# A change to a kernel

A Trainium2 kernel in raw Bass. Each change is traced through the code before it is run; then its result is given, and at the end why.

## The inputs

The reference program's inputs, by name, type and shape:

~~~text
L0_attn_hidden_states: float32 [8, 256, 256]
L0_attn_Wi: float32 [256, 256]
L0_attn_Wf: float32 [256, 256]
L0_attn_Wg: float32 [256, 256]
L0_attn_g_norm_weight: float32 [256]
L0_attn_Wo: float32 [256, 256]
L0_ffn_gate_w: float32 [8, 256]
L0_ffn_router_bias: float32 [8]
L0_ffn_W1: float32 [8, 256, 176]
L0_ffn_W3: float32 [8, 256, 176]
L0_ffn_W2: float32 [8, 176, 256]
L0_ffn_sw1: float32 [352, 256]
L0_ffn_sw3: float32 [352, 256]
L0_ffn_sw2: float32 [256, 352]
L1_attn_Wq: float32 [256, 256]
L1_attn_bq: float32 [256]
L1_attn_Wk: float32 [256, 256]
L1_attn_bk: float32 [256]
L1_attn_Wv: float32 [256, 256]
L1_attn_bv: float32 [256]
L1_attn_Wo: float32 [256, 256]
L1_attn_bo: float32 [256]
L1_ffn_gate_w: float32 [256, 16]
L1_ffn_expert_bias: float32 [16]
L1_ffn_shared_gate_w: float32 [256, 128]
L1_ffn_shared_up_w: float32 [256, 128]
L1_ffn_shared_down_w: float32 [128, 256]
L1_ffn_experts_gate_up: float32 [16, 256, 256]
L1_ffn_experts_down: float32 [16, 128, 256]
~~~

## The kernel

This version passes the check below. Parts that the changes do not touch are left out, as marked.

~~~python
import numpy as np
import concourse.bass as bass
from concourse import mybir
from contextlib import ExitStack
F32 = mybir.dt.float32
F16 = mybir.dt.float16
I32 = mybir.dt.int32
U32 = mybir.dt.uint32
ALU = mybir.AluOpType
ACT = mybir.ActivationFunctionType
AX = mybir.AxisListType
P = 128
HALF = P // 2
D = 256
KD = D // P
LINE = 16
ROW = D + LINE
TOKEN, OWNER = D, D + 1
R = 8
SPACE = 2048 + P
B, S = 8, 256
BT = S // P
T = B * S
NTT = T // P
GT = 4
NG = NTT // GT
GW = GT * P
EPS = 1e-5
HEADS = 4
HD = D // HEADS
SCORE_SCALE = 0.5
BIG = 1.0e30
def turns(tiles, q):
    return len(range(q, tiles, R))
def rows_due(m, j, q):
    return turns(j + 1, q) + sum(1 for i in range(q, j + 1, R) if i >= m.FULL)
def list_chunks(m):
# ... lines 38 to 46 stand in the diff
        self.TILES = self.FULL + experts
        parts = -(-hidden // P)
        assert hidden % parts == 0
# ... lines 50 to 56 stand in the diff
    ctx = ExitStack()
    with ctx:
        def sb(name, shape, dt=F32):
            return ctx.enter_context(nc.sbuf_tensor(name, shape, dt))
        def sem(name):
            return ctx.enter_context(nc.semaphore(name))
        X = sb("X", [P, NTT, D])
        XT = sb("XT", [P, KD, T])
        XN = sb("XN", [P, NTT, ROW])
        Y2 = sb("Y2", [P, NTT, D])
        ident = sb("ident", [P, P])
        ones = sb("ones", [P, P])
        ones16 = sb("ones16", [P, P], F16)
        before16 = sb("before16", [P, P], F16)
        iota = sb("iota", [P, P])
        tokens16 = sb("tokens16", [P, NTT], F16)
        tokens = sb("tokens", [P, NTT])
        lane_of = sb("lane_of", [P, 1])
        past_first = sb("past_first", [P, MAXE])
        spare = sb("spare", [P, MOE1.TILES])
        region = sb("region", [P, MAXE])
# ... lines 78 to 80 left out
        w13_at = sb("w13", [P, KD * MOE1.E * 2 * MOE1.H])
        w2_at = sb("w2", [P, MOE1.E * D])
        LAYERS = {}
        for n, m in (("f0", MOE0), ("f1", MOE1)):
            w2 = w2_at[:, :].rearrange("p (k e d) -> p k e d", k=len(m.KH), e=m.E)
            LAYERS[n] = dict(
# ... lines 87 to 89 left out
                w13=w13_at[:, 0:KD * m.E * 2 * m.H].rearrange("p (k e h) -> p k e h", k=KD, e=m.E),
                w2=[w2[0:kp, k] for k, kp in enumerate(m.KH)],
                s1=sb(n + "_s1", [P, KD, m.SH]),
                s3=sb(n + "_s3", [P, KD, m.SH]),
                s2=sb(n + "_s2", [P, len(m.KS), D]),
            )
        hw = {n: sb("h_" + n, [P, KD, D]) for n in ("wf", "wi", "wg", "wo")}
        hnorm = sb("h_norm", [P, KD])
        aw = {n: sb("a_" + n, [P, KD, D]) for n in ("wq", "wk", "wv", "wo")}
        abq = sb("a_bq", [P, KD])
        abk = sb("a_bk", [P, KD])
        abv = sb("a_bv", [P, D])
        abo = sb("a_bo", [P, D])
# ... lines 103 to 112 left out
        class Carve:
            def __init__(self):
                self.at = 0
            def __call__(self, *shape, dt=F32, parts=P):
# ... lines 117 to 122 left out
                assert self.at <= ARENA, self.at
# ... lines 124 to 142 left out
        f_carry = [c(MAXE) for _ in range(2)]
# ... lines 144 to 160 left out
        f_diag = c(3, HALF)
        f_spread = c(2, HALF)
        f_fixed = c(2, MAXE)
        f_lane = c(2, 48)
        f_off = c(48)
        f_mine = c(4)
        f_dest = c(4)
        f_eid = c(2, 48, dt=I32)
        f_start = c(3, 48, dt=I32)
        f_moved = c(2, MAXE)
        f_list1 = c(2)
        f_diag1 = c(2, 8)
        f_end = c(MAXE, dt=I32)
        tiles_at = c.at
        xs = c(R, ROW)
        xsT = [c(KD, P) for _ in range(2)]
        sg = [c(176) for _ in range(2)]
        hh = [c(176) for _ in range(2)]
        hT = [c(2, P) for _ in range(2)]
        ys = [c(D) for _ in range(R)]
        f_rows = c(48, dt=I32)
# ... lines 182 to 187 stand in the diff
        g_si = [c(GW) for _ in range(KD)]
        g_t1 = [c(GW) for _ in range(KD)]
        g_o = [c(GW) for _ in range(KD)]
        g_so = [c(GW) for _ in range(KD)]
        g_sq = c(2, KD, GW)
        g_gw = [c(GW) for _ in range(KD)]
        g_rows = c(P)
        g_ms = c(NTT)
        g_rms = c(NTT)
        g_t = c(2, KD, GW)
        c = Carve()
        c.at = tiles_at
        qT = c(2, KD, S)
        kT = c(2, KD, S)
        vv = c(2, BT, D)
        pm = [c(2, S) for _ in range(2)]
        pT = [c(2, S) for _ in range(2)]
        fT = c(2, KD, S)
        mx = [c(2) for _ in range(2)]
        nm = [c(2) for _ in range(2)]
        sm = [c(2) for _ in range(2)]
        ri = [c(2) for _ in range(2)]
        bank = [ctx.enter_context(nc.psum_tensor(f"bank{i}", [P, 512], F32)) for i in range(8)]
        x_rows = nc.dram_tensor("slot_rows", (MAXE * SPACE, ROW), F32, kind="Internal").ap()
        y_slots = nc.dram_tensor("result_slots", (MOE1.TILES * P, D), F32, kind="Internal").ap()
        y_rows = {n: nc.dram_tensor(n + "_result_rows", (2 * T + L["m"].TILES * P, D), F32, kind="Internal").ap()
# ... lines 214 to 216 left out
        order = [("const", [(ident, a["ident"]), (ones, a["ones"]), (ones16, a["ones16"]),
                            (before16, a["before16"]), (iota, a["iota"]),
                            (tokens16, a["tokens16"]), (spare, a["spare"])])]
        for n in ("f0", "h", "f1", "a"):
            if n in LAYERS:
# ... lines 222 to 226 left out
                for k, kp in enumerate(L["m"].KH):
                    w2.append((L["w2"][k], a[n + "_w2"][k0:k0 + kp]))
                    k0 += kp
# ... lines 230 to 237 left out
        def load_now(eng, name):
            for dst, src in dict(order)[name]:
                full = dst[tuple(slice(None) for _ in dst.shape)]
# ... lines 241 to 248 left out
        class Count:
            def __init__(self, of, start):
                self.sem, self.start = of, start
# ... lines 252 to 263 left out
        UNITS = [(0, 2), (2, 4), (4, 6), (6, 8), (8, 12), (12, 16)]
        def stage(number, kind, prev):
            nd = BY_DVE[kind]
            copies = 2 * NG
            totals = dict(stats=NTT, aggr=NG, stdev=NG, rstd=NG, xn_dve=NG * nd, xn_act=NG * (GT - nd),
                          xT_psum=copies, xT=copies)
# ... lines 270 to 275 left out
            if mixes:
                m = LAYERS[kind]["m"]
                nk, tiles = len(m.KS), m.TILES
                totals |= dict(combined1=NTT, slotted=NG, rl_psum=NG, rl_copied=NG, lg_psum=NG, scored=NG,
                               route=ROUTE_STEPS + 3 * (tiles // 4) + (FIRST_STEPS if m.FIRST else 0), both=NG, carried=NG, pos_psum=NG, listed=1, list_psum=1, experts=1, starts=1,
                               up=NG * nk, silu=NG * nk, hid=NG * nk, down=NTT, shared_added=NTT)
# ... lines 282 to 284 left out
                totals |= {k: tiles for k in ("r_xT_psum", "r_xT", "r_up", "r_silu", "r_hid", "r_hT_psum",
                                              "r_hT", "r_down", "r_y")}
                if m.FIRST:
                    totals |= dict(first_listed=1, first_psum=1, first_starts=1, first_experts=1)
                lists = dict(rows_out=[16 * 2 * GT * (NG - 1), 16 * 2 * GT], row_in=[16 * rows_due(m, tiles - 1, q) for q in range(R)], y_out=[16 * turns(tiles, q) for q in range(R)],
# ... lines 290 to 315 left out
        def scores_bank(s, g):
            return bank[0][:, P:] if early(s) and g < EARLY else bank[7][:, :]
        TRANSPOSED_AT = {0: 1, 2: 2, 3: 3}
        def ripe(b, c):
            h = 2 * b + c - 6
            return (h // 4, h % 4) if h >= 0 else (-1, 0)
        out_stored = sem("out_stored")
        def normalised(eng, s, g, t):
            nd = s["nd"]
            if t < nd:
                eng.wait_ge(*s["xn_dve"](nd * g + t + 1))
            else:
                eng.wait_ge(*s["xn_act"]((GT - nd) * g + t - nd + 1))
        HELD = {"f0": 2, "f1": 2}
        HELD_UP = {len(MOE0.KS): 11, len(MOE1.KS): 2}
        def down_bank(s, g, half):
            held = g - HELD[s["kind"]]
            if s["kind"] == "f1":
                return bank[((2, 4), (6, 7), (6, 7), (4, 5))[g][half]]
            return bank[(6, 7)[half] if held < 0 or held % 2 == 0 else (4, 5)[half]]
        def gate_bank(g, k, c):
# ... lines 337 to 342 stand in the diff
            return bank[6][:, 0:2 * LAYERS[s["kind"]]["m"].FIRST]
        def known(j):
            return isinstance(j, int)
        def after(j, n):
            return not known(j) or j >= n
        def sequences(body):
            for b in range(B):
                body(b, b % 2)
        def before(b, c):
            return (b, c - 1) if c else (b - 1, KD - 1)
        block = ctx.enter_context(nc.Block())
        @block.sync
        def _(sp):
            x_dram = a["x"].rearrange("(g t p) d -> g p t d", g=NG, p=P)
            def load_x(g):
                sp.dma_start(X[:, g * GT:(g + 1) * GT, :], x_dram[g]).then_inc(x_in[g], 16)
            load_x(0)
            load_now(sp, "const")
            sp.wait_ge(zeros_set, 1)
            load_x(1)
            sp.wait_ge(routers_set, len(LAYERS))
# ... lines 364 to 371 left out
            for n, s in enumerate(stages):
                if not s["mixes"]:
                    continue
                tiles = LAYERS[s["kind"]]["m"].TILES
                E = LAYERS[s["kind"]]["m"].E
                if s["prev"] is None:
                    sp.wait_ge(*s["ends"](1))
                    _, ends = nc.values_load_multi_w_load_instructions(
# ... lines 380 to 385 left out
                def starts(which, first, n, at):
                    _, got = nc.values_load_multi_w_load_instructions(
                        f_start[0:1, which, first:first + n], engines=(mybir.EngineType.SP,), min_val=0,
                        max_val=E * SPACE - P,
                        skip_runtime_bounds_check_because="the vector engine has limited them to the regions")
                    for k in range(n):
                        rows[which][first + k] = got[k]
                def load_rows(j):
                    q = j % R
# ... lines 395 to 403 left out
                    if m.FIRST and j == m.FULL:
# ... lines 405 to 407 left out
                    if j >= R:
                        sp.wait_ge(*s["r_xT_psum"](j - R + 1))
                        if j % 4 == 0:
                            sp.wait_ge(*s["dest"]((j - R) // 4 + 1))
                    if j < m.FULL:
                        sp.dma_start(xs[:, q, :], x_rows[bass.ds(rows[0][j], P), :]).then_inc(s["row_in"][q].sem, 16)
                    else:
                        e = j - m.FULL
                        kept = x_rows[bass.ds(rows[2][e], HALF), :] if m.FIRST else x_rows[e * SPACE:e * SPACE + HALF, :]
                        sp.dma_start(xs[HALF:P, q, :], kept).then_inc(s["row_in"][q].sem, 16)
                        sp.dma_start(xs[0:HALF, q, :], x_rows[bass.ds(rows[1][e], HALF), :]
# ... lines 419 to 422 left out
                for q in range(R):
                    sp.wait_ge(*s["y_out"][q](16 * turns(tiles, q)))
                first = y_rows[s["kind"]][0:T, :].rearrange("(u t p) d -> u p t d", t=2, p=P)
                second = y_rows[s["kind"]][T:2 * T, :].rearrange("(u t p) d -> u p t d", t=2, p=P)
                for u in range(2 * NG):
                    sp.dma_start(XN[:, 2 * u:2 * u + 2, 0:D], first[u]).then_inc(s["y_in"][u].sem, 16)
# ... lines 429 to 443 left out
        def _(pool):
# ... lines 445 to 451 left out
            def in_turn(s, g, t):
                if early(s) and g == 0:
                    pool.wait_ge(*s["prev"]["s_psum"](12 + t))
                elif s["kind"] == "f0":
# ... lines 456 to 459 left out
                    elif g == 3 and t == 2:
                        pool.wait_ge(*s["down"](GT))
# ... lines 462 to 466 left out
            for n, s in enumerate(stages):
                if not s["mixes"]:
                    continue
                tiles = LAYERS[s["kind"]]["m"].TILES
# ... lines 471 to 480 left out
                for j in range(tiles):
                    if j % 4 == 0:
                        pool.wait_ge(*s["dest"](j // 4 + 1))
                    pool.wait_ge(*s["r_y"](j + 1))
                    scatter(y_rows[s["kind"]], f_rows[:, j:j + 1], ys[j % R], s["y_out"][j % R])
                follows = stages[n + 1] if n + 1 < len(stages) else None
                if follows and follows["kind"] == "a":
                    for b in range(B):
# ... lines 489 to 491 left out
                        pool.tensor_tensor(X[:, span, :], X[:, span, :], abo[:, :].unsqueeze(1).broadcast_to((P, BT, D)),
                                           ALU.add).then_inc(follows["bo"].sem, 1)
        @block.scalar
        def _(act):
# ... lines 496 to 501 left out
            def normalise(s, g):
                act.wait_ge(*s["shift"](g + 1))
                for i in range(GT * g + s["nd"], GT * (g + 1)):
                    act.activation(XN[:, i, 0:D], X[:, i, :], ACT.Identity, scale=rs[:, i:i + 1],
                                   bias=shift[:, i:i + 1]).then_inc(s["xn_act"].sem, 1)
            def unit_stdev(s, n):
                first, end = UNITS[n]
                act.wait_ge(*s["aggr"](n + 1))
                act.activation(sd[:, first:end], mv[:, first:end, 1], ACT.Sqrt, bias=epsc[:, :]).then_inc(s["stdev"].sem, 1)
            def unit_normalise(s, n):
                act.wait_ge(*s["shift"](n + 1))
                for i in range(*UNITS[n]):
                    act.activation(XN[:, i, 0:D], X[:, i, :], ACT.Identity, scale=rs[:, i:i + 1],
                                   bias=shift[:, i:i + 1]).then_inc(s["xn_act"].sem, 1)
            def copy_pair(s, g, h, b):
                act.wait_ge(*s["xT_psum"](2 * g + h + 1))
                at = (GT * g + 2 * h) * P
                act.activation(XT[:, :, at:at + 2 * P], bank[b][:, :].rearrange("p (k n) -> p k n", k=KD),
                               ACT.Copy).then_inc(s["xT"].sem, 1)
# ... lines 521 to 523 left out
            def logits(s, g):
                act.wait_ge(*s["rl_psum"](g + 1))
                act.activation(lgT, logits_bank(s, g)[:, 0:P], ACT.Copy).then_inc(s["rl_copied"].sem, 1)
# ... lines 527 to 532 left out
            def mixture(s):
# ... lines 534 to 536 left out
                def shared_silu(n):
                    kp = m.KS[n % nk]
                    act.wait_ge(*s["up"](n + 1))
                    if n >= 2:
                        act.wait_ge(*s["hid"](n - 1))
                    act.activation(f_sg[n % 2][0:kp, :], bank[2 + n % 2][0:kp, :], ACT.Silu).then_inc(s["silu"].sem, 1)
                if not early(s):
                    stdev(s, 0)
                    normalise(s, 0)
                for g in range(EARLY if early(s) else 0, NG):
                    if not (early(s) and g == EARLY):
                        copy_pairs(s, g, (0, 1))
                    if g and nk > 1:
                        shared_silu(2 * g - 2)
                        shared_silu(2 * g - 1)
                    if g == 0 and nk > 1:
                        stdev(s, g + 1)
                    logits(s, g)
                    if nk == 1 and not early(s):
                        score(s, g)
                    if g + 1 < NG and not (g == 0 and nk > 1):
                        stdev(s, g + 1)
                    if nk > 1 or early(s):
                        score(s, g)
                    if g + 1 < NG:
                        normalise(s, g + 1)
                    if nk == 1:
                        for n in beside_choice(g):
                            shared_silu(n)
# ... lines 566 to 612 stand in the diff
                def forget(g):
                    for c in range(KD):
                        n = KD * g + c
                        act.wait_ge(*s["f_psum"](n + 1))
                        if g:
                            act.wait_ge(*s["scan"](n - KD + 1))
                        act.activation(g_keep[c], gate_bank(g, 0, c)[:, :], ACT.Sigmoid).then_inc(s["keep"].sem, 1)
                        act.activation(g_in[c], gate_bank(g, 0, c)[:, :], ACT.Sigmoid, scale=-1.0).then_inc(s["in_"].sem, 1)
                def squares(g):
                    act.wait_ge(*s["ms_psum"](g + 1))
                    if g:
                        act.wait_ge(*s["ms_back"](g))
                    act.activation(g_rows, bank[1][:, 0:P], ACT.Copy).then_inc(s["ms_rows"].sem, 1)
                def inputs(g):
                    for c in range(KD):
                        act.wait_ge(*s["i_psum"](KD * g + c + 1))
                        act.activation(g_si[c], gate_bank(g, 1, c)[:, :], ACT.Silu).then_inc(s["si"].sem, 1)
                def gate(g, c):
                    n = KD * g + c
                    act.wait_ge(*s["g_psum"](n + 1))
                    if g >= 2:
# ... lines 634 to 637 left out
                    act.activation(g_gw[c], gate_bank(g, 2, c)[:, :], ACT.Copy, scale=hnorm[:, c:c + 1]).then_inc(s["gw"].sem, 1)
                def output(g):
                    for c in range(KD):
# ... lines 641 to 644 left out
                        act.activation(g_so[c], g_o[c], ACT.Silu).then_inc(s["so"].sem, 1)
                def mean_squares(g):
                    act.wait_ge(*s["ms_back"](g + 1))
                    act.activation(g_ms[:, GT * g:GT * (g + 1)], bank[1][:, P:2 * P].rearrange("p (t q) -> p t q", q=Q)[:, :, 0],
                                   ACT.Sqrt, scale=1.0 / D, bias=epsc[:, :]).then_inc(s["ms"].sem, 1)
# ... lines 650 to 673 left out
            def attention(s):
# ... lines 675 to 695 left out
                def copy_pT(b, c):
# ... lines 697 to 699 left out
                    act.activation(pT[0], bank[4][:, :].rearrange("p (k n) -> p k n", k=2),
                                   ACT.Copy).then_inc(s["pT0"].sem, 1)
                def features(b, c, side):
                    act.wait_ge(*s["f_psum"](KD * b + c + 1))
                    act.activation(fT[:, side, c, :], bank[6][:, c * S:(c + 1) * S], ACT.Copy).then_inc(s["fT"].sem, 1)
# ... lines 705 to 757 left out
        def _(pe):
            loaded(pe, "const")
            def keep_busy(n, b):
                for _ in range(n):
                    pe.transpose(bank[b][:, 0:P], ident[:, :], ident[:, :])
            def transpose_pair(s, g, h, b):
                for t in (2 * h, 2 * h + 1):
                    normalised(pe, s, g, t)
                    for k in range(KD):
                        at = k * 2 * P + t % 2 * P
                        last = pe.transpose(bank[b][:, at:at + P], XN[:, GT * g + t, k * P:(k + 1) * P], ident[:, :])
                last.then_inc(s["xT_psum"].sem, 1)
            def transpose_pairs(s, g, banks):
                for h in range(2):
                    if g:
                        pe.wait_ge(*s["xT"](2 * (g - 1) + h + 1))
                    transpose_pair(s, g, h, banks[h])
            def logits(s, g):
                L = LAYERS[s["kind"]]
                pe.wait_ge(*s["xT"](2 * (g + 1)))
# ... lines 778 to 786 left out
            def logits_back(s, g):
# ... lines 788 to 792 left out
                pe.transpose(scores_bank(s, g)[:, 0:P], lgT, ident[:, :]).then_inc(s["lg_psum"].sem, 1)
# ... lines 794 to 805 left out
            def mixture(s):
# ... lines 807 to 809 left out
                def shared_up(n):
                    g, c = n // nk, n % nk
                    kp = m.KS[c]
                    if n >= 2:
                        pe.wait_ge(*s["hid"](n - 1))
                    for w, b in ((L["s1"], 2), (L["s3"], 4)):
                        for k in range(KD):
                            last = pe.matmul(bank[b + n % 2][0:kp, :], w[:, k, c * P:c * P + kp],
                                             XT[:, k, g * GW:(g + 1) * GW], start=(k == 0), stop=(k == KD - 1))
                    last.then_inc(s["up"].sem, 1)
                def shared_down(g):
                    pe.wait_ge(*s["hid"](nk * (g + 1)))
# ... lines 822 to 824 left out
                    for h in range(2):
# ... lines 826 to 829 left out
                        for t in (2 * h, 2 * h + 1):
                            for c, kp in enumerate(m.KS):
                                last = pe.matmul(down_bank(s, g, h)[:, t % 2 * D:(t % 2 + 1) * D],
                                                 f_HT[0:kp, (g * nk + c) % HTS, t * P:(t + 1) * P],
                                                 L["s2"][0:kp, c, :], start=(c == 0), stop=(c == nk - 1))
                            last.then_inc(s["down"].sem, 1)
# ... lines 836 to 864 left out
                        shared_up(2 * g)
                    if nk > 1 and g == 0:
                        positions(s, g)
                    else:
                        logits_back(s, g)
                    if nk == 1:
                        for n in beside_choice(g):
                            shared_up(n)
                        if m.FIRST and g == NG - 1:
                            first_lists()
                        positions(s, g)
                if nk > 1:
                    shared_up(2 * NG - 1)
                    positions(s, NG - 1)
                    shared_up(2 * NG)
                    shared_up(2 * NG + 1)
                    tile_lists()
                    pe.wait_ge(*s["experts"](1))
                    shared_down(0)
                    shared_up(2 * NG + 2)
                    shared_down(1)
# ... lines 886 to 898 stand in the diff
                    _, got = nc.values_load_multi_w_load_instructions(
                        f_eid[0:1, which, first:first + n], engines=(mybir.EngineType.PE,), min_val=0, max_val=E - 1,
                        skip_runtime_bounds_check_because="the vector engine has limited them to the experts")
                    for k in range(n):
                        chosen[which][first + k] = got[k]
                def whose(j):
                    if j < m.FULL:
                        return [(slice(0, P), bass.ds(chosen[0][j], 1))]
# ... lines 907 to 913 stand in the diff
                    elif nk == 1:
# ... lines 915 to 934 stand in the diff
                    elif j == 1 and m.FIRST:
# ... lines 936 to 942 stand in the diff
                    up(j)
                    if m.FIRST and j == 1:
                        tile_lists()
                    for chunk in list_chunks(m):
                        if chunk[3] and chunk[3] == j + 3:
# ... lines 948 to 988 stand in the diff
                loaded(pe, "h")
                released = [s["in_"], s["in_"], s["si"], s["si"], s["gw"], s["gw"]]
                def product(g, k, c):
                    w, psum = (("wf", s["f_psum"]), ("wi", s["i_psum"]), ("wg", s["g_psum"]))[k]
                    m = 3 * KD * g + KD * k + c
                    if m >= 4:
                        before_g, order = divmod(m - 4, 3 * KD)
                        pe.wait_ge(*released[order](KD * before_g + order % KD + 1))
                    for kk in range(KD):
                        last = pe.matmul(gate_bank(g, k, c)[:, :], hw[w][:, kk, c * P:(c + 1) * P],
                                         XT[:, kk, g * GW:(g + 1) * GW], start=(kk == 0), stop=(kk == KD - 1))
                    last.then_inc(psum.sem, 1)
                def next_pair(g, h):
                    pe.wait_ge(*s["xT"](2 * g + h))
                    transpose_pair(s, g, h, 0)
                def project(g):
                    pe.wait_ge(*s["xT"](2 * (g + 1)))
                    product(g, 0, 0)
                    product(g, 0, 1)
                    if g:
                        squares(g - 1)
# ... lines 1010 to 1030 left out
                def squares_back(g):
                    pe.wait_ge(*s["ms_rows"](g + 1))
                    pe.transpose(bank[1][:, P:2 * P], g_rows, ident[:, :]).then_inc(s["ms_back"].sem, 1)
                def project_out(g):
                    pe.wait_ge(*s["t"](KD * (g + 1)))
                    for t in range(GT):
# ... lines 1037 to 1039 left out
                        for c in range(KD):
                            last = pe.matmul(bank[6 + t % 2][:, 0:D], g_t[:, g % 2, c, t * P:(t + 1) * P], hw["wo"][:, c, :],
# ... lines 1042 to 1054 left out
            def attention(s):
# ... lines 1056 to 1063 left out
                def queries(b):
                    pe.wait_ge(*s["xT"](b + 1))
# ... lines 1066 to 1068 left out
                def keys(b):
                    pe.wait_ge(*s["q"](KD * (b + 1)))
                    g, at = ripe(b - 1, 1)
                    if at == 3 and 0 <= g < EARLY:
                        pe.wait_ge(*follows["xT"](2 * (g + 1)))
                    project(b, "wk", s["k_psum"])
                def values(b, side):
                    pe.wait_ge(*s["xT"](b + 1))
# ... lines 1077 to 1080 left out
                    for t in range(BT):
                        for k in range(KD):
                            last = pe.matmul(bank[7][:, t * D:(t + 1) * D], XT[:, k, (BT * b + t) * P:(BT * b + t + 1) * P],
# ... lines 1084 to 1098 left out
                def transpose_weights(b, c):
                    for h in range(2):
# ... lines 1101 to 1104 left out
                        for k in range(BT):
                            for q in range(BT):
                                last = pe.transpose(bank[4 + h][:, k * S + q * P:k * S + (q + 1) * P],
                                                    pm[h][:, q, k * P:(k + 1) * P], ident[:, :])
# ... lines 1109 to 1122 left out
                def project_out(b, side):
# ... lines 1124 to 1128 left out
                    for t in range(BT):
                        for c in range(KD):
                            last = pe.matmul(bank[7][:, t * D:(t + 1) * D], fT[:, side, c, t * P:(t + 1) * P],
                                             aw["wo"][:, c, :], start=(c == 0), stop=(c == KD - 1))
                    last.then_inc(s["o_psum"].sem, 1)
                def step(b, side):
                    for c in range(KD):
# ... lines 1136 to 1145 left out
                        if b in TRANSPOSED_AT:
                            pe.wait_ge(*s["xT"](2 * TRANSPOSED_AT[b] + c))
# ... lines 1148 to 1157 left out
                        if at == 2 and 0 <= g <= EARLY:
                            if g:
                                placed(follows, g)
                            else:
                                pe.wait_ge(*s["xT"](2 * NG))
# ... lines 1163 to 1189 left out
        def _(dve):
            def constants():
# ... lines 1192 to 1198 left out
                dve.memset(XN[:, :, D:ROW], 0.0).then_inc(numbers_set, 1)
# ... lines 1200 to 1202 left out
            def shared_add(s, g):
                for h in range(2):
                    dve.wait_ge(*s["down"](GT * g + 2 * (h + 1)))
# ... lines 1206 to 1208 left out
            def combine(s, g):
                late = 0 if s is stages[-1] else 1
                if g == late and s["kind"] == "f0":
# ... lines 1212 to 1216 left out
            def combine_pair(s, u):
                dve.wait_ge(*s["y_in"][u](32))
                for i in (2 * u, 2 * u + 1):
                    dve.scalar_tensor_tensor(X[:, i, :], XN[:, i, 0:D], wts[:, 0, i:i + 1], X[:, i, :],
# ... lines 1221 to 1232 left out
            def statistics(s, first, end):
                for i in range(first, end):
# ... lines 1235 to 1243 left out
            def unit(s, n):
                first, end = UNITS[n]
                for i in range(first, end):
# ... lines 1247 to 1263 left out
            def normalise(s, g):
                for i in range(GT * g, GT * g + s["nd"]):
                    dve.tensor_scalar(XN[:, i, 0:D], X[:, i, :], mv[:, i, 0:1], rs[:, i:i + 1],
# ... lines 1267 to 1273 left out
            def routing(s):
                L = LAYERS[s["kind"]]
                m = L["m"]
                E, nk, NT = m.E, len(m.KS), m.TILES
# ... lines 1278 to 1284 left out
                def by_choice(ap, first, tiles):
                    return ap[:, :, first * E:(first + tiles) * E].rearrange("p k (t e) -> p k t e", e=E)
# ... lines 1287 to 1291 left out
                def choose(g, first=True, second=True):
                    span = slice(GT * g, GT * (g + 1))
                    if first:
                        if g == 0:
# ... lines 1296 to 1298 left out
                            dve.memset(f_bound[:, 2, 0:1], float(2 * m.FULL))
# ... lines 1300 to 1314 left out
                                          ALU.add).then_inc(s["both"].sem, 1)
# ... lines 1316 to 1331 left out
                def first_lists():
# ... lines 1333 to 1348 left out
                    dve.tensor_tensor(f_diag1, ident[:, 0:m.FIRST].unsqueeze(1).broadcast_to((P, 2, m.FIRST)),
# ... lines 1350 to 1357 left out
                def tile_lists():
# ... lines 1359 to 1367 left out
                    chain(dve.tensor_scalar(f_bound[:, 1, 0:E + 1], f_cum[:, 1, 0:E + 1], float(m.FULL), None, ALU.min))
# ... lines 1369 to 1371 left out
                    chain(dve.tensor_tensor_scan(f_bound[:, 2, 1:E + 1], ones[:, 0:E], rest, float(2 * m.FULL), ALU.mult, ALU.add))
# ... lines 1373 to 1386 left out
                    dve.tensor_tensor(f_diag, ident[:, 0:HALF].unsqueeze(1).broadcast_to((P, 3, HALF)),
                                      f_list[:, :].unsqueeze(2).broadcast_to((P, 3, HALF)), ALU.mult).then_inc(s["listed"].sem, 1)
                lists = lists_bank(s)[:, 0:3 * HALF].rearrange("p (c j) -> p c j", c=3)
                spans = ((0, m.FULL), (2 * m.FULL, 2 * m.FULL + E))
                left = (m.FIRST, 0)
                def copy_lists():
# ... lines 1393 to 1402 left out
                    last.then_inc(s["experts"].sem, 1)
                fixed, split = f_fixed[:, :, 0:E], f_lane[:, :, m.FULL:NT]
                def limits():
                    (_, full), (at, end) = spans
                    dve.wait_ge(*s["experts"](1))
# ... lines 1408 to 1412 left out
                def lanes():
                    (_, full), (at, end) = spans
# ... lines 1415 to 1417 left out
                def dest(b):
                    js, qs = slice(4 * b, 4 * (b + 1)), slice(4 * (b % 2), 4 * (b % 2 + 1))
                    dve.wait_ge(*s["r_xT_psum"](4 * (b + 1)))
                    chain(dve.tensor_tensor(f_mine, xs[:, qs, OWNER], f_lane[:, 0, js], ALU.is_equal))
                    chain(dve.scalar_tensor_tensor(f_dest, f_mine, float(-T), xs[:, qs, TOKEN], ALU.mult, ALU.add))
# ... lines 1423 to 1439 left out
                def shared_hidden(first, end):
                    for n in range(first, end):
                        g, c = n // nk, n % nk
                        kp = m.KS[c]
                        dve.wait_ge(*s["silu"](n + 1))
                        if n >= HTS:
                            dve.wait_ge(*s["down"](GT * ((n - HTS) // nk + 1)))
                        dve.tensor_tensor(f_HT[0:kp, n % HTS, :], f_sg[n % 2][0:kp, :], bank[4 + n % 2][0:kp, :],
                                          ALU.mult).then_inc(s["hid"].sem, 1)
                return dict(steps=steps, choose=choose, place=place, tile_lists=tile_lists, copy_lists=copy_lists,
                            weights=weights, lanes=lanes, dest=dest, shared_hidden=shared_hidden, limits=limits, first_lists=first_lists,
                            copy_first=copy_first)
            ahead = {}
            def mixture(s):
                L = LAYERS[s["kind"]]
                m = L["m"]
                nk, NT = len(m.KS), m.TILES
                r = ahead["routing"] if early(s) else routing(s)
                steps, choose, place, tile_lists, copy_lists = (r[k] for k in ("steps", "choose", "place", "tile_lists", "copy_lists"))
                weights, lanes, dest, shared_hidden = (r[k] for k in ("weights", "lanes", "dest", "shared_hidden"))
# ... lines 1460 to 1495 left out
                            finish(g + 1)
                        if g == NG - 1:
                            copy_first()
                            shared_hidden(1, 2)
                        place(g)
                        if g == NG - 2:
                            shared_hidden(0, 1)
                            first_lists()
                if nk > 1:
                    place(NG - 1)
                else:
                    shared_add(s, 0)
                tile_lists()
                if nk > 1:
                    shared_hidden(2 * NG, 2 * NG + 1)
                    copy_lists()
                    limits()
                    lanes()
                    shared_add(s, 0)
                    shared_hidden(2 * NG + 1, 2 * NG + 3)
# ... lines 1516 to 1539 stand in the diff
                        limits()
                    if nk == 1 and j == 2:
                        lanes()
                        dest(0)
                    elif j % 4 == 1 and (j > 1 or nk > 1):
                        dest(j // 4)
# ... lines 1546 to 1562 stand in the diff
                    for g in range(HELD["f1"], NG if s["next"] is None else NG - 1):
                        shared_add(s, g)
                elif s["next"]["kind"] != "h":
                    for g in range(HELD["f0"], NG - 1):
                        shared_add(s, g)
                assert steps[0] == ROUTE_STEPS + 3 * (NT // 4) + (FIRST_STEPS if m.FIRST else 0), (steps, m.E)
            def recurrence(s):
                def front(g):
                    for c in range(KD):
                        n = KD * g + c
                        dve.wait_ge(*s["si"](n + 1))
                        dve.tensor_tensor(g_t1[c], g_si[c], g_in[c], ALU.mult).then_inc(s["t1"].sem, 1)
                        dve.wait_ge(*s["t1"](n + 1))
                        for b in range(GW // S):
                            seq = slice(b * S, (b + 1) * S)
                            last = dve.tensor_tensor_scan(g_o[c][:, seq], g_keep[c][:, seq], g_t1[c][:, seq], 0.0,
                                                          ALU.mult, ALU.add)
                        last.then_inc(s["scan"].sem, 1)
                def back(g):
                    for c in range(KD):
                        n = KD * g + c
# ... lines 1584 to 1593 left out
                def add_out(s, g):
                    for i in range(GT * g, GT * (g + 1)):
                        dve.wait_ge(*s["o_psum"](i + 1))
                        dve.scalar_tensor_tensor(X[:, i, :], bank[6 + i % 2][:, 0:D], g_rms[:, i:i + 1], X[:, i, :],
# ... lines 1598 to 1616 left out
            def attention(s):
# ... lines 1618 to 1620 left out
                def values(b, side):
# ... lines 1622 to 1624 left out
                    dve.tensor_tensor(vv[:, side], bank[7][:, :].rearrange("p (t d) -> p t d", t=BT),
                                      abv[:, :].unsqueeze(1).broadcast_to((P, BT, D)), ALU.add).then_inc(s["v"].sem, 1)
# ... lines 1627 to 1648 left out
                def add_out(b):
                    dve.wait_ge(*s["o_psum"](b + 1))
                    dve.wait_ge(*s["bo"](b + 1))
                    for t in range(BT):
                        x = X[:, BT * b + t, :]
                        dve.tensor_tensor(x, bank[7][:, t * D:(t + 1) * D], x, ALU.add).then_inc(s["x_new"].sem, 1)
                def step(b, side):
                    for c in range(KD):
# ... lines 1657 to 1692 left out
                        if at == 0 and 0 < g <= EARLY:
                            r["choose"](g - 1, first=False)
                    if b == B:
                        add_out(b - 1)
                def arrive(n):
                    first, end = UNITS[n]
                    dve.wait_ge(*s["prev"]["shared_added"](GT * (first // GT + 1)))
                    combine_pair(s["prev"], n)
                    dve.wait_ge(*s["prev"]["x_new"](end))
                    statistics(s, first, end)
# ... lines 1703 to 1725 left out
def constants():
    k = np.arange(P)
    return {
        "ident": np.eye(P, dtype=np.float32),
# ... lines 1730 to 1734 left out
        "spare": (2 * T + 1 + k[:, None] + P * np.arange(MOE1.TILES)[None, :]).astype(np.float32),
    }
def kernel(**inputs):
# ... lines 1738 to 1748 left out
    arrays["x"] = np.ascontiguousarray(v["L0_attn_hidden_states"].reshape(T, D))
    f0, f1, h, at = "L0_ffn_", "L1_ffn_", "L0_attn_", "L1_attn_"
# ... lines 1751 to 1758 left out
    arrays["f1_bias"] = np.broadcast_to(v[f1 + "expert_bias"], (P, MOE1.E)).copy()
# ... lines 1760 to 1771 left out
    arrays["a_bv"] = np.broadcast_to(v[at + "bv"], (P, D)).copy()
    arrays["a_bo"] = np.broadcast_to(v[at + "bo"], (P, D)).copy()
# ... lines 1774 to 1776 left out
    out = nc.dram_tensor("out_x", (T, D), F32, kind="ExternalOutput").ap()
    macaron_kernel(nc, args, out)
    r = _run(nc, [{"in_" + n: x for n, x in arrays.items()}], core_ids=[0])
    return r.results[0]["out_x"].reshape(B, S, D)
~~~

## The check

Each version is built for the chip and then run in the instruction-level simulator with its race detector on. The run must end, and the outputs must be finite and agree with the reference within bounds. A version can fail by a data race, a semaphore race, a deadlock, NaN or inf, wrong values, a read of memory that it has not written, or a refusal by the build. The simulator fills memory that was never written with NaN and refuses most reads of bytes that still belong to an earlier tile.

## Change 1, to the kernel above

~~~diff
--- before.py
+++ after.py
@@ -38,9 +38,14 @@
     full = [(0, 0, m.FIRST, 0)] if m.FIRST else []
     full += [(0, i, min(LINE, m.FULL - i), i) for i in range(m.FIRST, m.FULL, LINE)]
     return full + [(1, 0, m.E, m.FULL)]
+def pair_turned(m, a):
+    first = a + (m.TURNED if a == m.FULL else m.PLACES)
+    return range(first, min(a + 2 + m.PLACES, m.TILES))
 class Moe:
-    def __init__(self, experts, hidden, shared, first=0):
+    def __init__(self, experts, hidden, shared, first=0, turned=2, lag=1, out_lag=2, places=2):
         self.E, self.H, self.SH = experts, hidden, shared
+        self.TURNED, self.LAG, self.OUT_LAG, self.PLACES = turned, lag, out_lag, places
+        assert out_lag >= 2 * lag and out_lag % 2 == 0 and turned <= places
         self.FIRST = first
         assert first * P <= 2 * GW * (NG - 1) - experts * (P - 1)
         self.FULL = -(-((2 * T - 1) // HALF - experts) // 2)
@@ -50,7 +55,7 @@
         self.KH = [hidden // parts] * parts
         self.KS = [min(P, shared - k) for k in range(0, shared, P)]
 MOE0 = Moe(8, 176, 352)
-MOE1 = Moe(16, 128, 128, first=8)
+MOE1 = Moe(16, 128, 128, first=8, turned=3, lag=2, out_lag=4, places=4)
 MAXE = 16
 Q = 32
 def macaron_kernel(nc, a, out):
@@ -182,6 +187,13 @@
         f_sg = [c(GW) for _ in range(2)]
         HTS = 9
         f_HT = c(HTS, GW)
+        end_at = c.at
+        c.at -= (HTS - NG) * GW
+        xsT += [c(KD, P) for _ in range(2)]
+        sg += [c(MOE1.H) for _ in range(2)]
+        hh += [c(MOE1.H) for _ in range(2)]
+        hT += [c(1, P) for _ in range(2)]
+        assert c.at <= end_at
         c = Carve()
         g_keep = [c(GW) for _ in range(KD)]
         g_in = [c(GW) for _ in range(KD)]
@@ -337,6 +349,8 @@
             return bank[2 + (3 * KD * g + KD * k + c) % 4]
         def beside_choice(g):
             return range(max(g - 2, 0), max(g - 1, 0))
+        def of_tile(first, j, width):
+            return bank[first + j % 2][:, 0:width]
         def lists_bank(s):
             return bank[7]
         def first_bank(s):
@@ -566,47 +580,45 @@
                 made_already = 2 * NG - 2 if nk > 1 else HELD_UP[nk]
                 for n in range(made_already, HELD_UP[nk]):
                     shared_silu(n)
+                places = m.PLACES
                 def xT(j):
-                    q = j % R
                     act.wait_ge(*s["r_xT_psum"](j + 1))
-                    if j >= 2:
-                        act.wait_ge(*s["r_up"](j - 1))
-                    act.activation(xsT[q % 2], bank[q % 2][:, 0:D].rearrange("p (k n) -> p k n", k=KD),
+                    if j >= places:
+                        act.wait_ge(*s["r_up"](j - places + 1))
+                    act.activation(xsT[j % places], of_tile(0, j, D).rearrange("p (k n) -> p k n", k=KD),
                                    ACT.Copy).then_inc(s["r_xT"].sem, 1)
                 def silu(j):
-                    q = j % R
                     act.wait_ge(*s["r_up"](j + 1))
-                    if j >= 2:
-                        act.wait_ge(*s["r_hid"](j - 1))
-                    act.activation(sg[q % 2][:, 0:m.H], bank[2 + q % 2][:, 0:m.H], ACT.Silu).then_inc(s["r_silu"].sem, 1)
+                    if j >= places:
+                        act.wait_ge(*s["r_hid"](j - places + 1))
+                    act.activation(sg[j % places][:, 0:m.H], of_tile(2, j, m.H), ACT.Silu).then_inc(s["r_silu"].sem, 1)
                 def y(j):
                     q, r = j % R, j // R
                     act.wait_ge(*s["r_down"](j + 1))
                     if j >= R:
                         act.wait_ge(*s["y_out"][q](16 * r))
-                    act.activation(ys[q], bank[6 + q % 2][:, 0:D], ACT.Copy).then_inc(s["r_y"].sem, 1)
+                    act.activation(ys[q], of_tile(6, j, D), ACT.Copy).then_inc(s["r_y"].sem, 1)
                 def full_tile(j):
                     silu(j)
-                    xT(j + 2)
-                    if j >= 2:
-                        y(j - 2)
+                    xT(j + m.TURNED)
+                    if j >= m.OUT_LAG:
+                        y(j - m.OUT_LAG)
                 def split_pair(a):
                     b = a + 1
                     silu(a)
                     silu(b)
-                    y(a - 2)
-                    if b + 2 < m.TILES:
-                        xT(a + 2)
-                        xT(b + 2)
-                    y(a - 1)
-                xT(0)
-                xT(1)
+                    y(a - m.OUT_LAG)
+                    for j in pair_turned(m, a):
+                        xT(j)
+                    y(b - m.OUT_LAG)
+                for j in range(m.TURNED):
+                    xT(j)
                 for j in range(m.FULL):
                     full_tile(j)
                 for a in range(m.FULL, m.TILES, 2):
                     split_pair(a)
-                y(m.TILES - 2)
-                y(m.TILES - 1)
+                for j in range(m.TILES - m.OUT_LAG, m.TILES):
+                    y(j)
                 for n in range(HELD_UP[nk], NG * nk):
                     shared_silu(n)
             def recurrence(s):
@@ -886,13 +898,14 @@
                 else:
                     shared_down(0)
                     shared_down(1)
+                places = m.PLACES
                 def xT(j):
                     q = j % R
                     pe.wait_ge(*s["row_in"][q](16 * rows_due(m, j, q)))
                     if j >= 2:
                         pe.wait_ge(*s["r_xT"](j - 1))
                     for k in range(KD):
-                        last = pe.transpose(bank[q % 2][:, k * P:(k + 1) * P], xs[:, q, k * P:(k + 1) * P], ident[:, :])
+                        last = pe.transpose(of_tile(0, j, D)[:, k * P:(k + 1) * P], xs[:, q, k * P:(k + 1) * P], ident[:, :])
                     last.then_inc(s["r_xT_psum"].sem, 1)
                 chosen = [{}, {}]
                 def experts(which, first, n, at):
@@ -907,7 +920,6 @@
                     e = j - m.FULL
                     return [(slice(0, HALF), bass.ds(chosen[1][e], 1)), (slice(HALF, P), slice(e, e + 1))]
                 def up(j):
-                    q = j % R
                     pe.wait_ge(*s["r_xT"](j + 1))
                     if j >= 2:
                         pe.wait_ge(*s["r_hid"](j - 1))
@@ -915,20 +927,18 @@
                         pe.wait_ge(*s["shared_added"](GT))
                     for k in range(KD):
                         for lanes, e in whose(j):
-                            last = pe.matmul(bank[2 + q % 2][lanes, 0:2 * m.H], xsT[q % 2][:, k, lanes],
+                            last = pe.matmul(of_tile(2, j, 2 * m.H)[lanes], xsT[j % places][:, k, lanes],
                                              L["w13"][:, k, e, :], start=(k == 0), stop=(k == KD - 1))
                     last.then_inc(s["r_up"].sem, 1)
                 def hid(j):
-                    q = j % R
                     pe.wait_ge(*s["r_hid"](j + 1))
                     if j >= 2:
                         pe.wait_ge(*s["r_hT"](j - 1))
                     for k, kp in enumerate(m.KH):
-                        last = pe.transpose(bank[4 + q % 2][0:kp, k * P:(k + 1) * P],
-                                            hh[q % 2][:, k * kp:(k + 1) * kp], ident[:, :])
+                        last = pe.transpose(of_tile(4, j, 2 * P)[0:kp, k * P:(k + 1) * P],
+                                            hh[j % places][:, k * kp:(k + 1) * kp], ident[:, :])
                     last.then_inc(s["r_hT_psum"].sem, 1)
                 def down(j):
-                    q = j % R
                     pe.wait_ge(*s["r_hT"](j + 1))
                     if j >= 2:
                         pe.wait_ge(*s["r_y"](j - 1))
@@ -936,7 +946,7 @@
                         pe.wait_ge(*s["experts"](1))
                     for k, kp in enumerate(m.KH):
                         for lanes, e in whose(j):
-                            last = pe.matmul(bank[6 + q % 2][lanes, 0:D], hT[q % 2][0:kp, k, lanes],
+                            last = pe.matmul(of_tile(6, j, D)[lanes], hT[j % places][0:kp, k, lanes],
                                              L["w2"][k][:, e, :], start=(k == 0), stop=(k == len(m.KH) - 1))
                     last.then_inc(s["r_down"].sem, 1)
                 def full_tile(j):
@@ -948,41 +958,52 @@
                             if chunk[3] == m.FIRST:
                                 pe.wait_ge(*s["experts"](1))
                             experts(*chunk)
-                    xT(j + 2)
-                    if j >= 1:
-                        hid(j - 1)
-                    if j >= 2:
-                        down(j - 2)
+                    xT(j + m.TURNED)
+                    if j >= m.LAG:
+                        hid(j - m.LAG)
+                    if j >= m.OUT_LAG:
+                        down(j - m.OUT_LAG)
                 def split_pair(a):
                     b = a + 1
+                    early_hid = range(a - m.LAG, a) if a == m.FULL else ()
+                    late = m.LAG > 1
                     up(a)
                     up(b)
-                    if a == m.FULL:
-                        hid(a - 1)
-                    down(a - 2)
-                    if a > m.FULL:
-                        down(a - 1)
-                    if b + 2 < m.TILES:
-                        xT(a + 2)
-                        xT(b + 2)
-                    if a == m.FULL:
-                        down(a - 1)
-                    hid(a)
-                    hid(b)
+                    if not late:
+                        for j in early_hid:
+                            hid(j)
+                    down(a - m.OUT_LAG)
+                    if a > m.FULL or late:
+                        down(b - m.OUT_LAG)
+                    for j in pair_turned(m, a):
+                        xT(j)
+                    if late:
+                        hid(a - m.LAG)
+                        hid(b - m.LAG)
+                    else:
+                        if a == m.FULL:
+                            down(b - m.OUT_LAG)
+                        hid(a)
+                        hid(b)
                 loaded(pe, s["kind"] + "_experts")
                 pe.wait_ge(*s["first_experts" if m.FIRST else "experts"](1))
                 experts(*list_chunks(m)[0])
-                xT(0)
-                xT(1)
+                for j in range(m.TURNED):
+                    xT(j)
                 for j in range(m.FULL):
                     full_tile(j)
                 for a in range(m.FULL, m.TILES, 2):
                     split_pair(a)
+                if m.LAG > 1:
+                    down(m.TILES - 4)
+                    down(m.TILES - 3)
+                    hid(m.TILES - 2)
+                    hid(m.TILES - 1)
                 down(m.TILES - 2)
                 down(m.TILES - 1)
-                pe.wait_ge(*s["r_y"](m.TILES))
                 for n in range(HELD_UP[nk], NG * nk):
                     shared_up(n)
+                pe.wait_ge(*s["r_y"](m.TILES))
                 for g in range(HELD[s["kind"]], NG):
                     shared_down(g)
             def recurrence(s):
@@ -1516,24 +1537,23 @@
                     shared_add(s, 1)
                 else:
                     shared_add(s, 1)
+                places = m.PLACES
                 def hid(j):
-                    q = j % R
                     dve.wait_ge(*s["r_silu"](j + 1))
-                    if j >= 2:
-                        dve.wait_ge(*s["r_hT_psum"](j - 1))
-                    dve.tensor_tensor(hh[q % 2][:, 0:m.H], sg[q % 2][:, 0:m.H], bank[2 + q % 2][:, m.H:2 * m.H],
+                    if j >= places:
+                        dve.wait_ge(*s["r_hT_psum"](j - places + 1))
+                    dve.tensor_tensor(hh[j % places][:, 0:m.H], sg[j % places][:, 0:m.H], of_tile(2, j, 2 * m.H)[:, m.H:2 * m.H],
                                       ALU.mult).then_inc(s["r_hid"].sem, 1)
                 def hidT(j):
-                    q = j % R
                     dve.wait_ge(*s["r_hT_psum"](j + 1))
-                    if j >= 2:
-                        dve.wait_ge(*s["r_down"](j - 1))
+                    if j >= places:
+                        dve.wait_ge(*s["r_down"](j - places + 1))
                     for k, kp in enumerate(m.KH):
-                        last = dve.tensor_copy(hT[q % 2][0:kp, k, :], bank[4 + q % 2][0:kp, k * P:(k + 1) * P])
+                        last = dve.tensor_copy(hT[j % places][0:kp, k, :], of_tile(4, j, 2 * P)[0:kp, k * P:(k + 1) * P])
                     last.then_inc(s["r_hT"].sem, 1)
                 def full_tile(j):
-                    if j >= 1:
-                        hidT(j - 1)
+                    if j >= m.LAG:
+                        hidT(j - m.LAG)
                     hid(j)
                     if nk == 1 and j == 1:
                         copy_lists()
@@ -1546,17 +1566,25 @@
                 def split_pair(a):
                     b = a + 1
                     hid(a)
-                    if a == m.FULL:
-                        hidT(a - 1)
-                    hid(b)
-                    hidT(a)
-                    hidT(b)
+                    if m.LAG == 1:
+                        if a == m.FULL:
+                            hidT(a - 1)
+                        hid(b)
+                        hidT(a)
+                        hidT(b)
+                    else:
+                        hid(b)
+                        hidT(a - m.LAG)
+                        hidT(b - m.LAG)
                     if b % 4 == 1 and b + 2 < NT:
                         dest(b // 4)
                 for j in range(m.FULL):
                     full_tile(j)
                 for a in range(m.FULL, m.TILES, 2):
                     split_pair(a)
+                if m.LAG > 1:
+                    hidT(m.TILES - 2)
+                    hidT(m.TILES - 1)
                 weights()
                 shared_hidden(HELD_UP[nk], NG * nk)
                 if s["kind"] == "f1":
~~~

### Trace

1. Hunks in order.
- `pair_turned` and the new `Moe` fields; MOE1 gets TURNED 3, LAG 2, OUT_LAG 4, PLACES 4. MOE0 keeps 2, 1, 2, 2.
- Arena: two more each of `xsT`, `sg`, `hh`, `hT`, laid over the tail of `f_HT`.
- `of_tile(first, j, width)` picks bank `first + j % 2`.
- ACT: SBUF rings indexed by `j % places`, with waits on `r_up` and `r_hid`; xT runs ahead by TURNED and y trails by OUT_LAG.
- PE: the same rings, new tile order, a drain for LAG > 1, and the `r_y(TILES)` wait moved below `shared_up`.
- DVE: ring waits on `r_hT_psum` and `r_down`, a later `hidT`, a drain.

2. Constants. T = 2048 and (2T-1)//64 = 63. MOE1: FULL = ceil(47/2) = 24, TILES = 40, KH = [128], nk = 1. MOE0: FULL = ceil(55/2) = 28, TILES = 36, nk = 3. The asserts hold: 4 >= 4, 3 <= 4; 2 >= 2, 2 <= 2.

3. Does every tile get turned once? MOE1 prologue turns 0..2 and full tiles 0..23 turn 3..26. `pair_turned` at a=24 gives range(27, 30); at a=26, range(30, 32); at a=34, 38 and 39; at a=36 and 38, empty. MOE0 gives a+2, a+3 clipped at 36, as before. ACT and PE use one function, so 40 each.

4. Arena bytes. `c.at -= (HTS - NG) * GW` backs up 5*512 = 2560 words, to slot 4 of `f_HT`. The additions are 512 + 256 + 256 + 256 = 1280 words, below 2560. MOE1 uses f_HT slots n % 9 for n = 0..3 only. MOE0 uses all nine slots but its places are 2, so it never indexes the additions. `hT` of shape (1, P) is indexed with k = 0 only, and `hh` of 128 columns with 0:128. No overlap within a stage.

5. Do other stages' accesses to those bytes overlap in time? ACT's write of `xsT[2]` follows `r_xT_psum(3)`, which PE posts after all its earlier reads and after row loads that depend on routing. DVE's writes of `hT[2]` follow PE's `r_hT_psum(3)`. The attention carve, from `tiles_at`, is about 6270 words, while slot 4 starts at least 6000 + 1024 + 2048 words past `tiles_at`. A later `f_HT` write by DVE would follow its own reads of sg and PE posts. Closed on the printed lines; the stage list itself is not printed.

6. PSUM banks under the longer rings. Banks remain two deep, so their waits must remain two deep. PE xT: `r_xT(j - 1)`, meaning tile j-2 copied. up: `r_hid(j - 1)`, tile j-2 multiplied, and that DVE read came after `r_silu`. hid: `r_hT(j - 1)`. down: `r_y(j - 1)`. All four are kept with distance 2. j % 8 % 2 equals j % 2, so `of_tile` names the old banks.

7. SBUF rings at four places, tile 24. ACT xT(24) waits `r_up(21)`, so up(20) has read xsT[0]. silu(24) waits `r_hid(21)`, so sg[0] is free. DVE hid(24) waits `r_hT_psum(21)`, so hh[0] is free. hidT(24) waits `r_down(21)`, so hT[0] is free. Exact in each case.

8. Full tile schedule, MOE1 at j. PE: up(j), xT(j+3), hid(j-2), down(j-4). DVE: hidT(j-2), hid(j). ACT: silu(j), xT(j+3), y(j-4). Could DVE's hidT(j-2) before hid(j) form a cycle? It needs PE hid(j-2), placed behind up(j), which needs hid(j-2) on DVE (previous trips), and xT(j+3), which needs ACT xT(j+1), done at trip j-2. PE hid(j-2) needs hidT(j-4), also past. down(j-4) needs hidT(j-4) and y(j-6), past. ACT xT(j+3) needs up(j-1). No cycle.

9. First trips. At j=0 PE issues up(0), xT(3), the latter needing ACT xT(1) from the prologue. At j=1: up(1), `tile_lists()`, xT(4). DVE runs hid(0), then hid(1), `copy_lists()`. The lists sit in bank 7, and down(1) first writes bank 7 at j=5 with the `j == 1 and m.FIRST` arm waiting `experts(1)`. Bank 4 for hid(0) was used by shared_down(0); hid(0) waits `r_hid(1)`, behind shared_add(0) on DVE. Closed.

10. `dest` and row loads. dest(0) runs at j=2, then dest(1)..dest(5) at 5, 9, 13, 17, 21, and dest(6)..dest(9) at b=25, 29, 33, 37. Total 10. dest(6) needs `r_xT_psum(28)`, hence xT(27), in PE pair 24. That pair also turns tile 28, whose row load needs dest count (28-8)//4+1 = 6, met at j=21. Tile 32 is turned at a=28 and needs count 7, posted in DVE pair 24. dest(9) needs xT(39), turned at a=34. xT(8) at PE j=5 needs dest(0), from DVE j=2. No stall.

11. Expert registers. Chunks start at 0, 8, 24; loads at j=5 and j=21 precede up(8) and up(24). down(20), down(21) in pair 24 still use full-tile entries.

12. Pair 24. PE: up 24, 25; down 20, 21; xT 27, 28, 29; hid 22, 23. up(25) needs hid(23) on DVE, from trip 23. ACT: silu 24, 25; y(20); xT 27, 28, 29; y(21). y(20) needs down(20), issued before xT(27). xT(29) on ACT needs `r_up(26)`, done. DVE: hid 24, 25, then hidT 22, 23. hid(25) needs `r_hT_psum(22)`, i.e. hid(21) at PE trip 23. Pair 26's down(22), down(23) need hidT 22, 23 and y(20), y(21). Consistent.

13. Drain. PE pair 38 ends with hid 36, 37; then down 36, 37, hid 38, 39, down 38, 39. DVE pair 38 ends with hidT 36, 37, then 38, 39. ACT has y 34, 35, then 36..39. down(37) needs y(35), hid(38) needs hidT(36), down(38) needs y(36). Each name reaches 40.

14. Moved wait. Before, `r_y(TILES)` preceded `shared_up`, which writes banks 2+n%2 and 4+n%2. Is anything still reading them? down(39) waited `r_hT(40)`, so all reads of banks 4 and 5 ended; hid(39) waited `r_hid(40)`, covering banks 2 and 3 with silu included. Banks 6 and 7, read by y, are first rewritten in shared_down(2), still after the moved wait. ACT's shared_silu comes after the y's, and y needs no shared_up. The same holds for MOE0 with 36.

15. MOE0's pair with late False: up, up, hid(a-1) when a = 28, down(a-2), down(a-1) before or after xT as before, hid, hid. DVE with LAG 1 keeps the old order. Unchanged.

16. Operands stay legal: PE still writes PSUM, ACT and DVE read it, and `[lanes]` slices dim 0 only.

17. No fault emerges. The riskiest access is shared_up writing banks 4 and 5 before `r_y(TILES)`, closed by `pe.wait_ge(*s["r_hT"](j + 1))` in the last down calls; next is the overlay on f_HT, closed by MOE1's use of four slots. The forecast is a pass, with residual doubt in the unprinted stage lines.

Verdict before the run: it passes the check (chance of passing: 88 in 100).

### Result

The version passed the check. It also gave the right result on a Trainium2 chip.

## Why change 1 passed

A near version failed with a data race:

~~~text
PsumBankConflict: PSUM bank conflict (core 0): Activation READ(bank0) and the earlier PE WRITE(bank0) both use PSUM bank 0, partitions 0-31, and nothing orders them: the earlier instruction is PE instruction #1293 and engine Activation is only synchronized with PE instructions through #1289.
Prior Instruction I-8948 :  PE Matmult out=[dt.float32@bank0_set+384:[[512, 128], [1, 128]]] in=[dt.float32@ident_set:[[128, 128], [1, 128]], dt.float32@arena_set+4016:[[15008, 128], [1, 128]]] start_tensor_calc=True stop_tensor_calc=True is_transpose=True tile_size=(128, 128) tile_position=(0, 0)  update:S[r_xT_psum]++1
[cut]
~~~

From that version to this one (the hunks that bear on the fault; 5 others are left out):

~~~diff
--- before.py
+++ after.py
@@ -350,7 +350,6 @@
         def beside_choice(g):
             return range(max(g - 2, 0), max(g - 1, 0))
-        def of_tile(m, first, j, width):
-            at = 2 * P * (j % m.PLACES // 2)
-            return bank[first + j % 2][:, at:at + width]
+        def of_tile(first, j, width):
+            return bank[first + j % 2][:, 0:width]
         def lists_bank(s):
             return bank[7]
@@ -587,5 +586,5 @@
                     if j >= places:
                         act.wait_ge(*s["r_up"](j - places + 1))
-                    act.activation(xsT[j % places], of_tile(m, 0, j, D).rearrange("p (k n) -> p k n", k=KD),
+                    act.activation(xsT[j % places], of_tile(0, j, D).rearrange("p (k n) -> p k n", k=KD),
                                    ACT.Copy).then_inc(s["r_xT"].sem, 1)
                 def silu(j):
@@ -904,8 +903,8 @@
                     q = j % R
                     pe.wait_ge(*s["row_in"][q](16 * rows_due(m, j, q)))
-                    if j >= places:
-                        pe.wait_ge(*s["r_xT"](j - places + 1))
+                    if j >= 2:
+                        pe.wait_ge(*s["r_xT"](j - 1))
                     for k in range(KD):
-                        last = pe.transpose(of_tile(m, 0, j, D)[:, k * P:(k + 1) * P], xs[:, q, k * P:(k + 1) * P], ident[:, :])
+                        last = pe.transpose(of_tile(0, j, D)[:, k * P:(k + 1) * P], xs[:, q, k * P:(k + 1) * P], ident[:, :])
                     last.then_inc(s["r_xT_psum"].sem, 1)
                 chosen = [{}, {}]
~~~

In MOE1 four SBUF places now feed PSUM pairs that are still two banks deep. The place most easily broken is the PE's reuse of a bank at tile j+2. `of_tile(first, j, width)` picks `bank[first + j % 2]`, so tiles j-2 and j share a bank, and PE `xT(j)` keeps `if j >= 2` with `pe.wait_ge(*s["r_xT"](j - 1))`: ACT has copied tile j-2 out before the bank is written again. `up`, `hid` and `down` keep the same distance through `r_hid`, `r_hT` and `r_y`.

The near version split each bank into two 256-column halves and waited only `r_xT(j - places + 1)`, a distance of four. Its message names a PE transpose at bank0+384, which is 256 + 128: the upper half, k = 1, of a tile with j % 4 = 2. ACT was synchronized through #1289, four instructions before #1293. At two transposes per tile that is likely tile 2 written in the prologue while ACT reads tile 0.

The bytes were disjoint, but the rule goes by bank. The message reports bank 0, partitions 0-31. The Trainium skill's PSUM page says two engines on one bank and quadrant collide even at disjoint columns. The near version on the chip: not run.

The trace in hindsight. Step 6 decided it: the banks "remain two deep, so their waits must remain two deep", with all four PE waits listed. The near run shows that the transpose wait among them is needed; the other three distances follow by the same rule, without a message of their own. Step 17 names `shared_up` writing banks 4 and 5 before the `r_y(TILES)` wait as riskiest, although step 6 held the more exposed access. Step 5 rests partly on the stage list, which is not printed. The pass settles, for the simulator, the doubts about the `f_HT` overlay, the `dest` order and the drain; the chip result was also right.

To carry over. When SBUF rings are deepened but PSUM banks are not, check each PE write's wait against the number of tiles between uses of the same bank, counting disjoint column halves of a bank as the same place.
